# A change to a kernel

A Trainium2 kernel in Tile for eight cores. Each change is traced through the code before it is run; then its result is given, and at the end why.

## The inputs

From the reference program:

~~~python
kernel_name = 'mk_seq_preln_d1_jaxref_r4_6d8ef3'
~~~

The reference program's inputs, by name, type and shape, before any split over the cores:

~~~text
L0_attn_x: bfloat16 [8, 512, 512]
L0_attn_Wq: bfloat16 [512, 512]
L0_attn_Wk: bfloat16 [128, 512]
L0_attn_Wv: bfloat16 [128, 512]
L0_attn_memory: bfloat16 [128, 128]
L0_attn_memory_norm: bfloat16 [128, 1]
L0_attn_memory_weight: bfloat16 [1]
L0_ffn_router_w: bfloat16 [16, 512]
L0_ffn_e_bias: bfloat16 [16]
L0_ffn_gate_up_proj: bfloat16 [16, 384, 512]
L0_ffn_down_proj: bfloat16 [16, 512, 192]
L0_ffn_shared_gate_w: bfloat16 [192, 512]
L0_ffn_shared_up_w: bfloat16 [192, 512]
L0_ffn_shared_down_w: bfloat16 [512, 192]
~~~

## The kernel

This version passes the check below.

~~~python
from concourse import bass, mybir
from concourse.masks import make_identity
BF = mybir.dt.bfloat16
F32 = mybir.dt.float32
U32 = mybir.dt.uint32
I32 = mybir.dt.int32
ALU = mybir.AluOpType
ACT = mybir.ActivationFunctionType
AX = mybir.AxisListType
ET = mybir.EngineType
PSUM = bass.MemoryType.PSUM
NST = 4
EPS = 1e-5
class Plan:
    def __init__(self, caps):
        self.tasks = []
        self.free = {r: [0.0] * n for r, n in caps.items()}
    def add(self, eng, dur, fn, deps=(), prio=0.0, acq=(), rel=(), lag=None):
        t = dict(eng=eng, dur=dur, fn=fn, deps=[d for d in deps if d is not None], prio=prio, acq=acq, rel=rel,
                 lag=lag, end=None, n=len(self.tasks))
        self.tasks.append(t)
        return t
    def order(self, lat=0.25):
        todo, clock, done = list(self.tasks), {}, []
        while todo:
            best = {}
            for t in todo:
                if any(d["end"] is None for d in t["deps"]) or any(len(self.free[r]) < t["acq"].count(r) for r in t["acq"]):
                    continue
                at = clock.get(t["eng"], 0.0)
                for d in t["deps"]:
                    gap = d["lag"] if d["lag"] is not None else (0.07 if d["eng"] == t["eng"] else lat)
                    at = max(at, d["end"] + gap)
                for r in t["acq"]:
                    at = max(at, sorted(self.free[r])[t["acq"].count(r) - 1])
                best.setdefault(t["eng"], []).append((at, t))
            e = min(best, key=lambda k: min(a for a, _ in best[k]))
            first = min(a for a, _ in best[e])
            at, t = min(((a, t) for a, t in best[e] if a <= first + 0.03), key=lambda v: (v[1]["prio"], v[1]["n"]))
            for r in t["acq"]:
                self.free[r].remove(min(self.free[r]))
            t["end"] = at + t["dur"]
            t["at"] = at
            clock[t["eng"]] = t["end"]
            for r in t["rel"]:
                self.free[r].append(t["end"] + lat)
            todo.remove(t)
            done.append(t)
        return done
def input_shard_spec():
    ax = ("core_a", "core_b", "hbm")
    return {
        "L0_attn_x": (ax, None, None),
        "L0_ffn_gate_up_proj": (ax, None, None),
        "L0_ffn_down_proj": (ax, None, None),
    }
def kernel(tc, ins, outs):
    nc = tc.nc
    out = outs[0]
    x = ins["L0_attn_x"]
    with (
        tc.tile_pool(name="const", bufs=1) as cp,
        tc.tile_pool(name="work", bufs=2) as wp,
        tc.tile_pool(name="psum", bufs=1, space=PSUM) as pp,
        tc.tile_pool(name="dram", bufs=1, space=bass.MemoryType.DRAM) as dp,
    ):
        _body(tc, nc, ins, out, x, cp, wp, pp, dp)
def _body(tc, nc, ins, out, x, cp, wp, pp, dp):
    V, S, G, T = nc.vector, nc.scalar, nc.gpsimd, nc.tensor
    Eg = [cp.tile([128, 8, 1024], BF, name=f"Eg{j}") for j in range(3)]
    Ed = [cp.tile([128, 8, 512], BF, name=f"Ed{j}") for j in range(3)]
    outg = [dp.tile([8, 128, 512], BF, name=f"outg{s}") for s in range(NST - 1)]
    outl = [cp.tile([128, 8, 256], BF, name=f"outl{s}") for s in range(2)]
    with (
        tc.collective(
            replica_groups=[list(range(8))],
            shared_outs=[t[:] for t in Eg + Ed] + [t[:, :, :] for t in outg] + [t[:] for t in outl],
            sems=7 + NST,
        ) as cc,
        tc.manual_schedule(engines={ET.PE, ET.Activation, ET.DVE, ET.Pool}),
    ):
        sp_cm = tc.tile_pool(name="stage", bufs=1)
        sp = sp_cm.__enter__()
        pools = {}
        xin = cp.tile([128, NST, 512], BF, name="xin")
        for h in range(2):
            nc.sync.dma_start(out=xin[:, 2 * h:2 * h + 2, :],
                              in_=x[0, h * 256:(h + 1) * 256, :].rearrange("(s p) f -> p s f", p=128))
        wkv = sp.tile([128, 2, 512], BF, name="wkv")
        nc.scalar.dma_start(out=wkv[:, 0, :], in_=ins["L0_attn_Wk"][:, :])
        nc.scalar.dma_start(out=wkv[:, 1, :], in_=ins["L0_attn_Wv"][:, :])
        wq = sp.tile([128, 4, 512], BF, name="wq")
        nc.sync.dma_start(out=wq[:], in_=ins["L0_attn_Wq"].rearrange("(q p) h -> p q h", p=128))
        gup = ins["L0_ffn_gate_up_proj"]
        dwn = ins["L0_ffn_down_proj"]
        GU = sp.tile([128, 6, 512], BF, name="GU")
        Dn = sp.tile([128, 2, 4, 128], BF, name="Dn")
        Dt = sp.tile([128, 4, 128], BF, name="Dt")
        for e in range(2):
            ge = gup[e].rearrange("(a r) h -> r a h", a=2)
            nc.sync.dma_start(out=GU[:, 2 * e:2 * e + 2, :], in_=ge[0:128])
            de = dwn[e].rearrange("(b p) i -> p b i", p=128)
            nc.sync.dma_start(out=Dn[:, e], in_=de[:, :, 0:128])
            nc.sync.dma_start(out=Dt[:, :, 64 * e:64 * e + 64], in_=de[:, :, 128:192])
        for e in range(2):
            ge = gup[e].rearrange("(a r) h -> r a h", a=2)
            nc.sync.dma_start(out=GU[64 * e:64 * e + 64, 4:6, :], in_=ge[128:192])
        dum = cp.tile([128, 1], F32, name="dum")
        V.memset(dum[:], 0.0)
        S.activation(out=dum[:], in_=dum[:], func=ACT.Exp)
        ident = cp.tile([128, 128], BF, name="ident")
        make_identity(nc, ident[:])
        id32 = cp.tile([128, 128], F32, name="id32")
        G.tensor_copy(out=id32[:], in_=ident[:])
        mhalf = cp.tile([128, 4], F32, name="mhalf")
        G.memset(mhalf[:], -0.5)
        ones = cp.tile([128, 128], BF, name="ones")
        V.memset(ones[:], 1.0)
        on32 = cp.tile([128, 128], F32, name="on32")
        V.memset(on32[:], 1.0)
        wkT = cp.tile([128, 4, 128], BF, name="wkT")
        pid_ = cp.tile([128, 1], I32, name="pid_")
        G.iota(pid_[:], pattern=[[0, 1]], base=0, channel_multiplier=1)
        V.tensor_scalar(out=pid_[:], in0=pid_[:], scalar1=16, scalar2=None, op0=ALU.bitwise_and)
        msk = cp.tile([128, 2], F32, name="msk")
        V.tensor_copy(out=msk[:, 1:2], in_=pid_[:])
        V.tensor_scalar(out=msk[:, 0:1], in0=msk[:, 1:2], scalar1=-0.0625, scalar2=1.0, op0=ALU.mult, op1=ALU.add)
        V.tensor_scalar(out=msk[:, 1:2], in0=msk[:, 1:2], scalar1=0.0625, scalar2=None, op0=ALU.mult)
        vA = cp.tile([128, 4, 8, 17], BF, name="vA")
        G.memset(vA[:, :, :, 16:17], 1.0)
        mwb = cp.tile([128, 1], BF, name="mwb")
        nc.sync.dma_start(out=mwb[:], in_=ins["L0_attn_memory_weight"][:].partition_broadcast(128))
        memM = cp.tile([128, 128], BF, name="memM")
        nc.sync.dma_start(out=memM[:], in_=ins["L0_attn_memory"][:, :])
        nrm = cp.tile([128, 1], BF, name="nrm")
        nc.sync.dma_start(out=nrm[:], in_=ins["L0_attn_memory_norm"][:, :])
        SG = sp.tile([128, 4, 512], BF, name="SG")
        G.memset(SG[64:128, 2:4, :], 0.0)
        SD = sp.tile([128, 4, 256], BF, name="SD")
        G.memset(SD[:, :, 192:256], 0.0)
        for a, nm in ((0, "L0_ffn_shared_gate_w"), (1, "L0_ffn_shared_up_w")):
            nc.sync.dma_start(out=SG[:, a, :], in_=ins[nm][0:128, :])
            nc.sync.dma_start(out=SG[0:64, 2 + a, :], in_=ins[nm][128:192, :])
        nc.sync.dma_start(out=SD[:, :, 0:192], in_=ins["L0_ffn_shared_down_w"].rearrange("(b p) i -> p b i", p=128))
        rw = sp.tile([128, 512], BF, name="rw")
        G.memset(rw[:], 0.0)
        nc.sync.dma_start(out=rw[0:16, :], in_=ins["L0_ffn_router_w"][:, :])
        ebb = cp.tile([128, 16], BF, name="ebb")
        nc.sync.dma_start(out=ebb[:], in_=ins["L0_ffn_e_bias"][:].partition_broadcast(128))
        iota = cp.tile([128, 4, 16], F32, name="iota")
        G.iota(iota[:], pattern=[[0, 4], [1, 16]], base=0, channel_multiplier=0, allow_small_or_imprecise_dtypes=True)
        TAGS = ["gu", "y", "gu", "S", "pv", "S"]
        tpi = [0]
        def tp_psum(tags):
            tpi[0] += 1
            tag = tags[tpi[0] % len(tags)]
            return pp.tile([128, 4, 128], BF, name="tp", tag=tag, bufs=1 if tag in ("y", "pv") else 2)
        def tp4(dst, srcs, eng, tags=TAGS):
            ps = tp_psum(tags)
            for i, s_ in enumerate(srcs):
                T.transpose(ps[:, i, :], s_, ident[:])
            if dst is None:
                return ps
            if eng is V:
                V.tensor_copy(out=dst, in_=ps[:])
            else:
                S.copy(out=dst, in_=ps[:])
        def blk(t, n=4):
            return [t[:, 128 * k:128 * (k + 1)] for k in range(n)]
        ksum = cp.tile([128, 2], F32, name="ksum")
        jnk = wp.tile([128, 2, 512], BF, name="P", bufs=6)
        def centre(a):
            S.activation(out=jnk[:, a, :], in_=wkv[:, a, :], func=ACT.Copy, scale=-1.0 / 512,
                         accum_out=ksum[:, a:a + 1])
            S.activation(out=wkv[:, a, :], in_=wkv[:, a, :], func=ACT.Identity, bias=ksum[:, a:a + 1])
        centre(0)
        xT = cp.tile([128, 4, 512], BF, name="xT")
        mv = cp.tile([128, NST, 2], F32, name="mv")
        ve = cp.tile([128, NST], F32, name="ve")
        rs = cp.tile([128, NST], F32, name="rs")
        def stat(st):
            bs = wp.tile([128, 6], F32, name="bs")
            V.bn_stats(out=bs[:], in_=xin[:, st, :])
            V.bn_aggr(out=mv[:, st, :], in_=bs[:])
        def rstd(h):
            V.tensor_scalar(out=ve[:, 2 * h:2 * h + 2], in0=mv[:, 2 * h:2 * h + 2, 1], scalar1=EPS, scalar2=None,
                            op0=ALU.add)
            G.tensor_tensor(out=rs[:, 2 * h:2 * h + 2], in0=ve[:, 2 * h:2 * h + 2], in1=mhalf[:, 0:2], op=ALU.pow)
        def xtp(st, eng):
            tp4(xT[:, :, st * 128:(st + 1) * 128], blk(xin[:, st, :]), eng)
        for st in range(NST):
            xtp(st, S)
        stat(0)
        stat(1)
        rstd(0)
        stat(2)
        psk = tp4(wkT[:], blk(wkv[:, 0, :]), V)
        stat(3)
        rstd(1)
        wqT = cp.tile([128, 4, 4, 128], BF, name="wqT")
        tp4(wqT[:, 0], blk(wq[:, 0, :]), V)
        Rd = wp.tile([128, 2, 128], F32, name="Rd", bufs=1)
        V.tensor_scalar(out=Rd[:, 0, :], in0=id32[:], scalar1=mv[:, 0, 0:1], scalar2=None, op0=ALU.mult)
        V.tensor_scalar(out=Rd[:, 1, :], in0=id32[:], scalar1=rs[:, 0:1], scalar2=None, op0=ALU.mult)
        Rh = wp.tile([128, NST, 128], BF, name="Rh", bufs=1)
        for st in range(NST):
            S.activation(out=Rh[:, st, :], in_=ident[:], func=ACT.Copy, scale=rs[:, st:st + 1])
        mscr = dp.tile([2, NST, 128], F32, name="mscr")
        mrs = cp.tile([128, 2, 512], F32, name="mrs")
        nc.sync.dma_start(out=mscr[0].rearrange("s p -> p s"), in_=mv[:, :, 0])
        nc.sync.dma_start(out=mscr[1].rearrange("s p -> p s"), in_=rs[:])
        for a in range(2):
            nc.sync.dma_start(out=mrs[:, a, 128:512],
                              in_=mscr[a, 1:4].rearrange("s p -> (s p)").partition_broadcast(128))
        kps = pp.tile([128, 512], F32, name="prj", tag="S", bufs=2)
        for k in range(4):
            T.matmul(kps[:], lhsT=wkT[:, k, :], rhs=xT[:, k, :], start=(k == 0), stop=(k == 3))
        rsb = wp.tile([128, 512], F32, name="rsb", bufs=1)
        centre(1)
        rps = pp.tile([128, 512], F32, name="rsp", tag="y")
        T.matmul(rps[:], lhsT=ones[:], rhs=Rh[:].rearrange("p s t -> p (s t)"), start=True, stop=True)
        S.copy(out=rsb[:], in_=rps[:])
        mps = pp.tile([128, 2, 128], F32, name="qb", tag="S", bufs=2)
        T.matmul(mps[:], lhsT=on32[:], rhs=Rd[:], start=True, stop=True)
        S.copy(out=mrs[:, :, 0:128], in_=mps[:])
        nws = cp.tile([128, 4], F32, name="nws")
        wps = pp.tile([128, 4], F32, name="wsq", tag="y")
        kT = cp.tile([128, 2, 512], BF, name="kT")
        def nws_mm(q):
            for k in range(4):
                T.matmul(wps[:, q:q + 1], lhsT=wqT[:, q, k, :], rhs=ones[:, 0:1], start=(k == 0), stop=(k == 3))
        def nws_ev(qs):
            S.activation(out=nws[:, qs], in_=wps[:, qs], func=ACT.Copy, scale=-1.0)
        def k_ev(e):
            V.scalar_tensor_tensor(out=kT[:, e, :], in0=kps[:], scalar=msk[:, e:e + 1], in1=rsb[:], op0=ALU.mult,
                                   op1=ALU.mult)
        state = {}
        def q_mm(st, qs=(0, 1, 2, 3)):
            ss = slice(st * 128, (st + 1) * 128)
            if ("qp", st) not in state:
                state[("qp", st)] = pp.tile([128, 4, 128], F32, name="q", tag="gu", bufs=2)
            ps = state[("qp", st)]
            for q in qs:
                for k in range(4):
                    T.matmul(ps[:, q, :], lhsT=wqT[:, q, k, :], rhs=xT[:, k, ss], start=(k == 0), stop=(k == 3))
        def q_c(st, qs):
            ps = state[("qp", st)]
            ss = slice(st * 128, (st + 1) * 128)
            if qs[0] == 0:
                state[("qc", st)] = wp.tile([128, 4, 128], F32, name="qc", bufs=1)
                state[("qT", st)] = wp.tile([128, 4, 128], BF, name="qT")
            qc = state[("qc", st)]
            for q in qs:
                V.scalar_tensor_tensor(out=qc[:, q, :], in0=mrs[:, 0, ss], scalar=nws[:, q:q + 1], in1=ps[:, q, :],
                                       op0=ALU.mult, op1=ALU.add)
            n = len(qs)
            V.tensor_tensor(out=state[("qT", st)][:, qs[0]:qs[0] + n, :], in0=qc[:, qs[0]:qs[0] + n, :],
                            in1=mrs[:, 1:2, ss].to_broadcast([128, n, 128]), op=ALU.mult)
        def q_32(st):
            qc = state.pop(("qc", st))
            q32 = wp.tile([128, 4, 128], F32, name="q32", bufs=1)
            G.tensor_tensor(out=q32[:], in0=qc[:], in1=mrs[:, 1:2, st * 128:(st + 1) * 128].to_broadcast([128, 4, 128]),
                            op=ALU.mult)
            state[("q32", st)] = q32
        def sig_min(st):
            mn = wp.tile([128, 4, 128], F32, name="mn", bufs=1)
            V.tensor_scalar(out=mn[:], in0=state[("q32", st)][:], scalar1=0.0, scalar2=None, op0=ALU.min)
            state[("mn", st)] = mn
        def sig_act(st):
            mn = state[("mn", st)]
            e0 = wp.tile([128, 4, 128], F32, name="e0", bufs=1)
            S.activation(out=e0[:], in_=mn[:], func=ACT.Exp)
            S.activation(out=mn[:], in_=mn[:], func=ACT.Tanh, scale=0.5)
            state[("e0", st)] = e0
        def sig_u(st):
            mn = state[("mn", st)]
            V.scalar_tensor_tensor(out=mn[:], in0=state[("e0", st)][:], scalar=1.0, in1=mn[:], op0=ALU.add,
                                   op1=ALU.mult)
        def sig_s(st):
            e0 = state[("e0", st)]
            G.tensor_tensor(out=e0[:], in0=state[("mn", st)][:], in1=e0[:], op=ALU.subtract)
        def sig_fin(st):
            mn = state.pop(("mn", st))
            e0 = state.pop(("e0", st))
            q32 = state.pop(("q32", st))
            V.scalar_tensor_tensor(out=mn[:], in0=e0[:], scalar=3.0, in1=mn[:], op0=ALU.add, op1=ALU.mult)
            V.scalar_tensor_tensor(out=q32[:], in0=mn[:], scalar=0.5, in1=q32[:], op0=ALU.mult, op1=ALU.max)
            sgh = wp.tile([128, 4, 128], BF, name="sgh", bufs=1)
            V.tensor_copy(out=sgh[:], in_=q32[:])
            state[("sg", st)] = (sgh, q32)
        def sig_lo(st):
            sgh, sg = state[("sg", st)]
            sgl = wp.tile([128, 4, 128], BF, name="sgl", bufs=1)
            G.tensor_tensor(out=sgl[:], in0=sg[:], in1=sgh[:], op=ALU.subtract)
            state[("sgl", st)] = sgl
        def xa_den(st):
            sgh, sg = state[("sg", st)]
            dn = pp.tile([128, 4], F32, name="dn", tag="gu", bufs=2)
            for q in range(4):
                T.matmul(dn[:, q:q + 1], lhsT=sg[:, q, :], rhs=nrm32[:], start=True, stop=True)
            state[("dn", st)] = dn
        def xa_rd(st):
            rd = wp.tile([128, 4], F32, name="rd")
            V.reciprocal(out=rd[:], in_=state.pop(("dn", st))[:])
            V.tensor_scalar(out=rd[:], in0=rd[:], scalar1=wv[:, 0:1], scalar2=None, op0=ALU.mult)
            state[("rd", st)] = rd
        def xa_num(st):
            sgh, sg = state.pop(("sg", st))
            sgl = state.pop(("sgl", st))
            ps = pp.tile([128, 4, 128], F32, name="nm", tag="gu", bufs=2)
            for q in range(4):
                T.matmul(ps[:, q, :], lhsT=sgh[:, q, :], rhs=memM[:], start=True, stop=False)
                T.matmul(ps[:, q, :], lhsT=sgl[:, q, :], rhs=memM[:], start=False, stop=True)
            state[("nm", st)] = ps
        def xa_fin(st):
            ps = state.pop(("nm", st))
            rd = state.pop(("rd", st))
            xa = wp.tile([128, 512], F32, name="xa")
            for q in range(4):
                V.scalar_tensor_tensor(out=xa[:, 128 * q:128 * (q + 1)], in0=ps[:, q, :],
                                       scalar=rd[:, q:q + 1], in1=xin[:, st, 128 * q:128 * (q + 1)],
                                       op0=ALU.mult, op1=ALU.add)
            state[("xa", st)] = xa
        def qk(st, i, halves=(0, 1)):
            q, e = i // 2, i % 2
            qT = state[("qT", st)]
            sp = {h: pp.tile([128, 2, 512], F32, name="S", tag="S", bufs=2) for h in halves}
            for tt in range(4):
                for m in range(4):
                    if m // 2 not in sp:
                        continue
                    rows = slice(32 * m, 32 * m + 32)
                    T.matmul(sp[m // 2][:, m % 2, tt * 128:(tt + 1) * 128], lhsT=kT[rows, e, tt * 128:(tt + 1) * 128],
                             rhs=qT[rows, q, :], start=True, stop=True, tile_position=(32 * m, 0))
            state.setdefault(("S", st, i), {}).update(sp)
            state.setdefault(("P", st, i), [])
        def ex(st, i, half):
            P = wp.tile([128, 2, 512], BF, name="P", bufs=6)
            S.activation(out=P[:], in_=state[("S", st, i)][half][:], func=ACT.Exp, scale=0.25)
            state[("P", st, i)].append(P)
        def pv(st, i):
            q, e = i // 2, i % 2
            Ps = state.pop(("P", st, i))
            if e == 0:
                state["pv"] = pp.tile([128, 8, 17], F32, name="pv", tag="pv")
            pvt = state["pv"]
            for m in range(4):
                h = 2 * m + e
                for tt in range(4):
                    T.matmul(pvt[:, h, :], lhsT=Ps[m // 2][:, m % 2, tt * 128:(tt + 1) * 128], rhs=vA[:, tt, h, :],
                             start=(tt == 0), stop=(tt == 3))
            if e == 1:
                state[("pvt", st, q)] = pvt
        def pv_ev(st, q):
            pvt = state.pop(("pvt", st, q))
            if q == 0:
                state[("x2", st)] = wp.tile([128, 512], F32, name="x2", bufs=3)
            rc = wp.tile([128, 8, 1], F32, name="rc")
            V.reciprocal(out=rc[:], in_=pvt[:, :, 16:17])
            fs = slice(128 * q, 128 * (q + 1))
            V.tensor_tensor(out=state[("x2", st)][:, fs].rearrange("p (h d) -> p h d", h=8), in0=pvt[:, :, 0:16],
                            in1=rc[:].to_broadcast([128, 8, 16]), op=ALU.mult)
        def x2_add(st):
            x2 = state[("x2", st)]
            V.tensor_tensor(out=x2[:], in0=x2[:], in1=state.pop(("xa", st))[:], op=ALU.add)
            bs = wp.tile([128, 6], F32, name="bs")
            V.bn_stats(out=bs[:], in_=x2[:])
            m2 = wp.tile([128, 2], F32, name="m2")
            V.bn_aggr(out=m2[:], in_=bs[:])
            v2 = wp.tile([128, 1], F32, name="v2")
            V.tensor_scalar(out=v2[:], in0=m2[:, 1:2], scalar1=EPS, scalar2=None, op0=ALU.add)
            state[("ln2", st)] = (m2, v2)
        def ln_pow(st):
            m2, v2 = state[("ln2", st)]
            r2 = wp.tile([128, 1], F32, name="r2")
            G.tensor_tensor(out=r2[:], in0=v2[:], in1=mhalf[:, 0:1], op=ALU.pow)
            state[("r2", st)] = r2
        def ln_n(st):
            x2 = state[("x2", st)]
            m2, _ = state.pop(("ln2", st))
            r2 = state.pop(("r2", st))
            nh = wp.tile([128, 512], BF, name="nh", bufs=1)
            V.tensor_scalar(out=nh[:], in0=x2[:], scalar1=m2[:, 0:1], scalar2=r2[:, 0:1], op0=ALU.subtract,
                            op1=ALU.mult)
            n32 = wp.tile([128, 512], F32, name="n32", bufs=1)
            V.tensor_scalar(out=n32[:], in0=x2[:], scalar1=m2[:, 0:1], scalar2=r2[:, 0:1], op0=ALU.subtract,
                            op1=ALU.mult)
            nl = wp.tile([128, 512], BF, name="nl", bufs=1)
            V.tensor_tensor(out=nl[:], in0=n32[:], in1=nh[:], op=ALU.subtract)
            state[("n", st)] = (nh, nl)
        def x2_tp(st):
            nh, nl = state.pop(("n", st))
            ps = pp.tile([128, 8, 128], BF, name="x2tp", tag="gu", bufs=2)
            for i, src in enumerate((nh, nl)):
                for k in range(4):
                    T.transpose(ps[:, 4 * i + k, :], src[:, 128 * k:128 * (k + 1)], ident[:])
            state[("tp", st)] = ps
        def x2_ev(st):
            x2T = pools["w2"].tile([128, 8, 128], BF, name="x2T")
            V.tensor_copy(out=x2T[:], in_=state.pop(("tp", st))[:])
            state[("x2T", st)] = x2T
        def lg_mm(st):
            x2T = state[("x2T", st)]
            lg = pp.tile([128, 16], F32, name="lg", tag="gu", bufs=2)
            for i in range(8):
                T.matmul(lg[:], lhsT=x2T[:, i, :], rhs=rT[:, i % 4, 0:16], start=(i == 0), stop=(i == 7))
            state[("lg", st)] = lg
        def lg_tanh(st):
            th = wp.tile([128, 16], F32, name="th")
            S.activation(out=th[:], in_=state.pop(("lg", st))[:], func=ACT.Tanh, scale=0.5)
            state[("th", st)] = th
        def topk(st):
            th = state.pop(("th", st))
            sc = wp.tile([128, 16], F32, name="sc")
            V.tensor_scalar(out=sc[:], in0=th[:], scalar1=0.5, scalar2=0.5, op0=ALU.mult, op1=ALU.add)
            sel = wp.tile([128, 16], F32, name="sel")
            V.tensor_tensor(out=sel[:], in0=sc[:], in1=eb32[:], op=ALU.add)
            mx = wp.tile([128, 8], F32, name="mx")
            ix = wp.tile([128, 8], U32, name="ix")
            V.max_with_indices(out_max=mx[:], out_indices=ix[:], in_=sel[:])
            ixf = wp.tile([128, 4, 1], F32, name="ixf")
            V.tensor_copy(out=ixf[:, :, 0], in_=ix[:, 0:4])
            eq = wp.tile([128, 4, 16], F32, name="eq", bufs=1)
            V.tensor_tensor(out=eq[:], in0=iota[:], in1=ixf[:].to_broadcast([128, 4, 16]), op=ALU.is_equal)
            mk = wp.tile([128, 16], F32, name="mk")
            V.tensor_reduce(out=mk[:], in_=eq[:].rearrange("p a b -> p b a"), axis=AX.X, op=ALU.add)
            cm = wp.tile([128, 16], F32, name="cm")
            sm = wp.tile([128, 1], F32, name="sm")
            V.scalar_tensor_tensor(out=cm[:], in0=mk[:], scalar=1.0, in1=sc[:], op0=ALU.mult, op1=ALU.mult,
                                   accum_out=sm[:])
            V.tensor_scalar(out=sm[:], in0=sm[:], scalar1=1e-20, scalar2=None, op0=ALU.add)
            rr = wp.tile([128, 1], F32, name="rr")
            V.reciprocal(out=rr[:], in_=sm[:])
            cw = cws[st % 2]
            V.tensor_scalar(out=cw[:, 0:16].rearrange("p (j r) -> p r j", j=2),
                            in0=cm[:].rearrange("p (r j) -> p r j", j=2), scalar1=rr[:, 0:1], scalar2=0.5,
                            op0=ALU.mult, op1=ALU.mult)
        def c_tp(st):
            cps = pp.tile([128, 128], BF, name="ctp", tag="gu", bufs=2)
            T.transpose(cps[:], cws[st % 2][:], ident[:])
            state[("ctp", st)] = cps
        def c_ev(st):
            cs = wp.tile([16, 128], BF, name="cs")
            V.tensor_copy(out=cs[:], in_=state.pop(("ctp", st))[0:16, :])
            scr = dp.tile([16, 128], BF, name=f"scr{st}")
            nc.sync.dma_start(out=scr[:, :], in_=cs[:])
            cb = pools["w2"].tile([128, 24, 128], BF, name="cb")
            for j in range(2):
                nc.sync.dma_start(out=cb[:, 8 * j:8 * j + 8, :], in_=scr[8 * j:8 * j + 8, :].partition_broadcast(128))
            nc.sync.dma_start(out=cb[0:64, 16:24, :], in_=scr[0:8, :].partition_broadcast(64))
            nc.sync.dma_start(out=cb[64:128, 16:24, :], in_=scr[8:16, :].partition_broadcast(64))
            state[("cb", st)] = cb
        NBU = 8
        shw = [cp.tile([128, 3, 4, 128], BF, name=f"shw{j}") for j in range(2)]
        pairs = []
        for j in range(2):
            f = shw[j][:].rearrange("p a b c -> p (a b c)")
            pairs.append((f[:, 0:1024], f[:, 1024:1536], None))
        for j in range(3):
            for R in range(8):
                pairs.append((Eg[j][:, R, :], Ed[j][:, R, :], j * 8 + R))
        NB = len(pairs) // 2
        def moe_gu(st, b):
            x2T = state[("x2T", st)]
            gu = pp.tile([128, 2, 2, 128], F32, name="gu", tag="gu", bufs=2)
            for a in range(2):
                for i in range(2):
                    w = pairs[2 * b + i][0]
                    for k in range(4):
                        T.matmul(gu[:, i, a, :], lhsT=w[:, a * 512 + k * 128:a * 512 + (k + 1) * 128],
                                 rhs=x2T[:, k, :], start=(k == 0), stop=(k == 3))
            state[("gu", st, b)] = gu
        def moe_t(st, b):
            tt_ = pools["w2"].tile([128, 2, 128], BF, name="tt", bufs=3)
            S.activation(out=tt_[:], in_=state[("gu", st, b)][:, :, 0, :], func=ACT.Tanh, scale=0.5)
            state[("t", st, b)] = tt_
        def moe_A(st, b):
            gu = state.pop(("gu", st, b))
            A = pools["w2"].tile([128, 2, 128], BF, name="A", bufs=2)
            V.scalar_tensor_tensor(out=A[:], in0=state.pop(("t", st, b))[:], scalar=1.0, in1=gu[:, :, 0, :],
                                   op0=ALU.add, op1=ALU.mult)
            B = pools["w2"].tile([128, 2, 128], BF, name="B", bufs=NBU)
            V.tensor_tensor(out=B[:], in0=A[:], in1=gu[:, :, 1, :], op=ALU.mult)
            state[("B", st, b)] = B
        def moe_h(st, b):
            B = state.pop(("B", st, b))
            h = pools["w2"].tile([128, 2, 128], BF, name="h", bufs=14)
            ci = pairs[2 * b][2]
            if ci is None:
                V.tensor_scalar(out=h[:], in0=B[:], scalar1=0.5, scalar2=None, op0=ALU.mult)
            else:
                V.tensor_tensor(out=h[:], in0=B[:], in1=state[("cb", st)][:, ci:ci + 2, :], op=ALU.mult)
            state[("h", st, b)] = h
        def moe_dn(st, b, cs=slice(0, 512), last=True):
            if b == 0:
                state[("y", st, cs.start)] = pp.tile([128, 512], F32, name="y", tag="pv" if cs.start else "y")
            y = state[("y", st, cs.start)]
            h = state.pop(("h", st, b)) if last else state[("h", st, b)]
            for i in range(2):
                T.matmul(y[:, cs], lhsT=h[:, i, :], rhs=pairs[2 * b + i][1][:, cs], start=(b == 0 and i == 0),
                         stop=(b == NB - 1 and i == 1))
        def moe_out(st, cs=slice(0, 512)):
            o = pools["w2"].tile([128, 512], BF, name="o", bufs=1)
            V.tensor_tensor(out=o[:, cs], in0=state.pop(("y", st, cs.start))[:, cs], in1=state[("x2", st)][:, cs],
                            op=ALU.add)
            state[("o", st)] = o
        def moe_send(st, cs=slice(0, 512)):
            o = state.pop(("o", st))
            rows = slice(st * 128, (st + 1) * 128)
            if st < NST - 1:
                og = outg[st][:, :, :]
                inc = cc.remote_dma_broadcast_einops(og, o[:], remote_sem=cc.sems[6 + st], repeat="R p f -> S R p f")
                cc.wait_inc(cc.sems[6 + st], inc, acquire=[og])
                for r in range(0, 8, 2):
                    nc.sync.dma_start(out=out[r:r + 2, rows, :], in_=outg[st][r:r + 2, :, :])
            else:
                hf = cs.start // 256
                sem = cc.sems[6 + st + hf]
                inc = cc.remote_dma_broadcast_einops(outl[hf][:], o[:, cs], remote_sem=sem, repeat="R p f -> S p R f")
                cc.wait_inc(sem, inc, acquire=[outl[hf][:]])
                nc.sync.dma_start(out=out[:, rows, cs].rearrange("r p f -> p r f"), in_=outl[hf][:])
        nws_mm(0)
        nws_ev(slice(0, 1))
        q_mm(0, (0,))
        k_ev(0)
        q_c(0, [0])
        for q in range(1, 4):
            tp4(wqT[:, q], blk(wq[:, q, :]), (S, V, S)[q - 1], ["gu", "pv"])
        k_ev(1)
        qk(0, 0)
        for q in range(1, 4):
            nws_mm(q)
        q_mm(0, (1, 2, 3))
        nws_ev(slice(1, 4))
        ex(0, 0, 0)
        ex(0, 0, 1)
        q_c(0, [1, 2, 3])
        wvT = cp.tile([128, 4, 128], BF, name="wvT")
        wt = cp.tile([128, 1], F32, name="wt")
        wv = cp.tile([128, 1], F32, name="wv")
        w1m = cp.tile([128, 1], F32, name="w1m")
        vsc = cp.tile([128, NST], F32, name="vsc")
        nrm32 = cp.tile([128, 1], F32, name="nrm32")
        eb32 = cp.tile([128, 16], F32, name="eb32")
        cws = [cp.tile([128, 128], BF, name=f"cw{i}") for i in range(2)]
        rT = cp.tile([128, 4, 128], BF, name="rT")
        mines = [cp.tile([128, 3, 4, 128], BF, name=f"mine{j}") for j in range(3)]
        def w_tanh():
            S.activation(out=wt[:], in_=mwb[:], func=ACT.Tanh, scale=0.5)
        def w_prep():
            V.tensor_scalar(out=wv[:], in0=wt[:], scalar1=0.5, scalar2=0.5, op0=ALU.mult, op1=ALU.add)
            V.tensor_scalar(out=w1m[:], in0=wt[:], scalar1=-0.5, scalar2=0.5, op0=ALU.mult, op1=ALU.add)
            V.tensor_scalar(out=vsc[:], in0=rs[:], scalar1=w1m[:, 0:1], scalar2=None, op0=ALU.mult)
            V.tensor_copy(out=nrm32[:], in_=nrm[:])
            V.tensor_copy(out=eb32[:], in_=ebb[:])
        def v_mm(tts):
            if "psv" not in state:
                state["psv"] = pp.tile([128, 4, 128], F32, name="prjv", tag="y")
            psv = state["psv"]
            for tt in tts:
                for k in range(4):
                    T.matmul(psv[:, tt, :], lhsT=xT[:, k, tt * 128:(tt + 1) * 128], rhs=wvT[:, k, :],
                             start=(k == 0), stop=(k == 3))
        def v_ev():
            psv = state.pop("psv")
            for tt in range(4):
                V.tensor_scalar(out=vA[:, tt, :, 0:16], in0=psv[:, tt, :].rearrange("p (h d) -> p h d", h=8),
                                scalar1=vsc[:, tt:tt + 1], scalar2=None, op0=ALU.mult)
        MO = 120
        HALF = 12
        PVO = 20
        P = Plan({"S": 2, "gu": 2, "y": 1, "pv": 1, "P": 3, "h": 14, "x2": 3, "cb": 2, "xT": 2, "xa": 2, "qT": 2,
                  "q32": 1, "sg": 1, "n": 1, "o": 1, "Bu": NBU})
        A_ = P.add
        def tptask(dst, srcs, tag, prio, deps=(), d=0.3):
            box = []
            def pe():
                ps = pp.tile([128, 4, 128], BF, name="tp", tag=tag, bufs=1 if tag in ("y", "pv") else 2)
                for i, s_ in enumerate(srcs):
                    T.transpose(ps[:, i, :], s_, ident[:])
                box.append(ps)
            a = A_("PE", d, pe, deps, prio, acq=(tag,))
            a["stage"] = True
            return A_("DVE", 0.34, lambda: V.tensor_copy(out=dst, in_=box[0][:]), [a], prio, rel=(tag,))
        A_("ACT", 1.8, None, (), -100)
        wv1 = A_("ACT", 0.1, w_tanh, (), -80)
        wv2 = A_("DVE", 0.4, w_prep, [wv1], -80)
        tv = tptask(wvT[:], blk(wkv[:, 1, :]), "gu", -50)
        v1 = A_("PE", 0.55, lambda: v_mm((0, 1)), [tv], -50, acq=("y",))
        v1 = A_("PE", 0.55, lambda: v_mm((2, 3)), [v1], -50)
        v2 = A_("DVE", 1.05, v_ev, [v1, wv2], -50, rel=("y",))
        A_("Pool", 0.3, lambda: [G.memset(t[:], 0.0) for t in cws], (), 5)
        wsend, dma_prev = {}, None
        for j in range(3):
            m_ = mines[j]
            tg = [tptask(m_[:, a], blk(GU[:, 2 * j + a, :]), "gu", 30 + 10 * j) for a in range(2)]
            srcs = [Dn[:, j, b, :] for b in range(4)] if j < 2 else [Dt[:, b, :] for b in range(4)]
            td = tptask(m_[:, 2], srcs, "gu", 31 + 10 * j)
            def send(j=j, d=0):
                m2_ = mines[j][:].rearrange("p a b c -> p (a b c)")
                dst, src = ((Eg[j], m2_[:, 0:1024]), (Ed[j], m2_[:, 1024:1536]))[d]
                inc = cc.remote_dma_broadcast_einops(dst[:], src, remote_sem=cc.sems[2 * j + d],
                                                     repeat="R p f -> S p R f")
                cc.wait_inc(cc.sems[2 * j + d], inc, acquire=[dst[:]])
            sg_ = A_("Pool", 0.1, send, tg, 30 + 10 * j)
            sd_ = A_("Pool", 0.1, lambda j=j: send(j, 1), [td, sg_], 31 + 10 * j)
            g_ = A_("DMA", 6.0, None, [sg_], 30 + 10 * j, lag=2.0)
            d_ = A_("DMA", 3.0, None, [sd_], 31 + 10 * j, lag=2.0)
            wsend[j] = (g_, d_)
        shd = {}
        for j in range(2):
            for a in range(3):
                srcs = blk(SG[:, 2 * j + a, :]) if a < 2 else [SD[:, b, 128 * j:128 * (j + 1)] for b in range(4)]
                shd[j, a] = tptask(shw[j][:, a], srcs, "gu", 45 + j)
        trT = tptask(rT[:], blk(rw[:]), "gu", 44)
        qT, xaD = [None] * NST, [None] * NST
        mrD = A_("DMA", 0.1, None, (), -100, lag=8.0)
        for st in range(NST):
            pr = -60 + 100 * st if st else 45
            if st:
                a = A_("PE", 0.55, lambda st=st: q_mm(st, (0, 1)), [], pr, acq=("gu", "qT"))
                a = A_("PE", 0.55, lambda st=st: q_mm(st, (2, 3)), [a], -30)
                qT[st] = A_("DVE", 1.65, lambda st=st: q_c(st, [0, 1, 2, 3]), [a, mrD], -1, acq=("q32",),
                            rel=("gu",))
            a = A_("Pool", 1.15, lambda st=st: q_32(st), [qT[st]], pr, acq=("sg",))
            a = A_("DVE", 0.34, lambda st=st: sig_min(st), [a], pr)
            a = A_("ACT", 1.05, lambda st=st: sig_act(st), [a], pr - 1)
            a = A_("DVE", 0.61, lambda st=st: sig_u(st), [a], pr)
            a = A_("Pool", 1.25, lambda st=st: sig_s(st), [a], pr)
            a = A_("DVE", 1.85, lambda st=st: sig_fin(st), [a], pr, rel=("q32",) if st else ())
            dn = A_("PE", 0.25, lambda st=st: xa_den(st), [a], pr, acq=("gu",))
            r_ = A_("DVE", 0.2, lambda st=st: xa_rd(st), [dn, wv2], pr, rel=("gu",))
            lo = A_("Pool", 1.15, lambda st=st: sig_lo(st), [a], pr)
            nm = A_("PE", 0.53, lambda st=st: xa_num(st), [lo, dn], pr, acq=("gu",))
            xaD[st] = A_("DVE", 1.05, lambda st=st: xa_fin(st), [nm, r_], pr, acq=("xa",), rel=("gu", "sg"))
        prev_pv = pqk = pg = ph = None
        for st in range(NST):
            evs = []
            for i in range(8):
                n = 8 * st + i
                pr = 10 + 12.5 * n
                if 0 < n < HALF:
                    a = A_("PE", 0.5, lambda st=st, i=i: qk(st, i, (0,)), [qT[st], pqk], pr, acq=("S",))
                    e0 = A_("ACT", 0.91, lambda st=st, i=i: ex(st, i, 0), [a], pr, acq=("P",), rel=("S",))
                    a = A_("PE", 0.5, lambda st=st, i=i: qk(st, i, (1,)), [a], pr, acq=("S",))
                    e1 = A_("ACT", 0.91, lambda st=st, i=i: ex(st, i, 1), [a, e0], pr, rel=("S",))
                    pqk = a
                elif n:
                    a = A_("PE", 0.6, lambda st=st, i=i: qk(st, i), [qT[st], pqk], pr, acq=("S", "S"))
                    e0 = A_("ACT", 0.91, lambda st=st, i=i: ex(st, i, 0), [a], pr, acq=("P",), rel=("S",))
                    e1 = A_("ACT", 0.91, lambda st=st, i=i: ex(st, i, 1), [a, e0], pr, rel=("S",))
                    pqk = a
                else:
                    e1 = A_("ACT", 0.0, None, [], -99, acq=("P", ))
                p_ = A_("PE", 0.42, lambda st=st, i=i: pv(st, i), [e1, v2, prev_pv], pr + PVO,
                        acq=("pv",) if i % 2 == 0 else (), rel=("P",))
                prev_pv = p_
                if i % 2:
                    evs.append(A_("DVE", 0.33, lambda st=st, q=i // 2: pv_ev(st, q), [p_], -10, rel=("pv",),
                                  acq=("x2",) if i == 1 else ()))
            P0 = -5
            a = A_("DVE", 1.4, lambda st=st: x2_add(st), evs + [xaD[st]], P0, rel=("xa", "qT") if st else ("xa",))
            a = A_("Pool", 0.5, lambda st=st: ln_pow(st), [a], P0)
            a = A_("DVE", 1.3, lambda st=st: ln_n(st), [a], P0, acq=("n",))
            a = A_("PE", 0.55, lambda st=st: x2_tp(st), [a], P0, acq=("gu",))
            x2t = A_("DVE", 0.6, lambda st=st: x2_ev(st), [a], P0, acq=("xT",), rel=("gu", "n"))
            a = A_("PE", 0.25, lambda st=st: lg_mm(st), [x2t, trT], P0, acq=("gu",))
            a = A_("ACT", 0.07, lambda st=st: lg_tanh(st), [a], P0, rel=("gu",))
            a = A_("DVE", 1.2, lambda st=st: topk(st), [a], P0)
            a = A_("PE", 0.1, lambda st=st: c_tp(st), [a], P0, acq=("gu",))
            a = A_("DVE", 0.13, lambda st=st: c_ev(st), [a], P0, acq=("cb",), rel=("gu",))
            a = A_("DMA", 0.03, None, [a], P0, lag=2.2)
            cbD = A_("DMA", 2.4, None, [a], P0, lag=2.2)
            pd = None
            for b in range(NB):
                pr = 60 + MO + 100 * st + 100 * b / NB
                wg, wd = [], []
                for i in range(2):
                    pi = 2 * b + i
                    if pi < 2:
                        wg += [shd[pi, 0], shd[pi, 1]]
                        wd += [shd[pi, 2]]
                    else:
                        j = (pi - 2) // 8
                        wg.append(wsend[j][0])
                        wd.append(wsend[j][1])
                g = A_("PE", 1.06, lambda st=st, b=b: moe_gu(st, b), [x2t, pg] + wg, pr, acq=("gu", "Bu"))
                t = A_("ACT", 0.27, lambda st=st, b=b: moe_t(st, b), [g], -2)
                B = A_("DVE", 0.74, lambda st=st, b=b: moe_A(st, b), [t], 0, rel=("gu",))
                fin = st == NST - 1
                h = A_("DVE", 0.2, lambda st=st, b=b: moe_h(st, b), [B, ph] + ([cbD] if b else []), -0.5, acq=("h",),
                       rel=("Bu",))
                pg, ph = g, h
                cs = slice(0, 256) if fin else slice(0, 512)
                pd = A_("PE", 0.27 if fin else 0.53, lambda st=st, b=b, cs=cs, fin=fin: moe_dn(st, b, cs, not fin),
                        [h, pd] + wd, pr - 20, acq=("y",) if b == 0 else (),
                        rel=(() if fin else ("h",)) + (("cb", "xT") if b == NB - 1 else ()))
            o = A_("DVE", 0.33 if fin else 0.6, lambda st=st, cs=cs: moe_out(st, cs), [pd], -20, acq=("o",),
                   rel=("y",) + (() if fin else ("x2",)))
            A_("Pool", 0.1, lambda st=st, cs=cs: moe_send(st, cs), [o], -20, rel=("o",))
        cs = slice(256, 512)
        for b in range(NB):
            pd = A_("PE", 0.27, lambda b=b: moe_dn(NST - 1, b, cs, True), [pd], 2000, acq=("pv",) if b == 0 else ())
        o = A_("DVE", 0.33, lambda: moe_out(NST - 1, cs), [pd], -20, acq=("o",))
        A_("Pool", 0.1, lambda: moe_send(NST - 1, cs), [o], -20)
        seq = P.order()
        print("PLAN", max(t["end"] for t in seq), {e: round(sum(t["dur"] for t in seq if t["eng"] == e), 1) for e in ("PE", "ACT", "DVE", "Pool", "DMA")})
        last = max(i for i, t in enumerate(seq) if t.get("stage"))
        for i, t in enumerate(seq):
            if t["fn"] is not None:
                t["fn"]()
            if i == last:
                sp_cm.__exit__(None, None, None)
                w2_cm = tc.tile_pool(name="work2", bufs=2)
                pools["w2"] = w2_cm.__enter__()
        w2_cm.__exit__(None, None, None)
~~~

## The check

Each version is built for the chip and then run in the instruction-level simulator with its race detector on. The run must end, and the outputs must be finite and agree with the reference within bounds. A version can fail by a data race, a semaphore race, a deadlock, NaN or inf, wrong values, a read of memory that it has not written, or a refusal by the build. The simulator fills memory that was never written with NaN and refuses most reads of bytes that still belong to an earlier tile. Tile gives a tile its slot at its first write; tiles of one tag take their slots in the order in which the code first writes them, while other ready work may be reordered; a deadlock over slots is found when the kernel is built.

## Change 1, to the kernel above

~~~diff
--- before.py
+++ after.py
@@ -70,12 +70,13 @@
     Eg = [cp.tile([128, 8, 1024], BF, name=f"Eg{j}") for j in range(3)]
     Ed = [cp.tile([128, 8, 512], BF, name=f"Ed{j}") for j in range(3)]
     outg = [dp.tile([8, 128, 512], BF, name=f"outg{s}") for s in range(NST - 1)]
+    okA = cp.tile([128, 8, 4], F32, name="okA")
     outl = [cp.tile([128, 8, 256], BF, name=f"outl{s}") for s in range(2)]
     with (
         tc.collective(
             replica_groups=[list(range(8))],
-            shared_outs=[t[:] for t in Eg + Ed] + [t[:, :, :] for t in outg] + [t[:] for t in outl],
-            sems=7 + NST,
+            shared_outs=[t[:] for t in Eg + Ed] + [t[:, :, :] for t in outg] + [t[:] for t in outl] + [okA[:]],
+            sems=8 + NST,
         ) as cc,
         tc.manual_schedule(engines={ET.PE, ET.Activation, ET.DVE, ET.Pool}),
     ):
@@ -126,6 +127,10 @@
         V.tensor_copy(out=msk[:, 1:2], in_=pid_[:])
         V.tensor_scalar(out=msk[:, 0:1], in0=msk[:, 1:2], scalar1=-0.0625, scalar2=1.0, op0=ALU.mult, op1=ALU.add)
         V.tensor_scalar(out=msk[:, 1:2], in0=msk[:, 1:2], scalar1=0.0625, scalar2=None, op0=ALU.mult)
+        rcs = cp.tile([128, NST, 32], F32, name="rcs")
+        okM = cp.tile([128, 4], F32, name="okM")
+        okf = cp.tile([128, 1], F32, name="okf")
+        oki = cp.tile([128, 1], I32, name="oki")
         vA = cp.tile([128, 4, 8, 17], BF, name="vA")
         G.memset(vA[:, :, :, 16:17], 1.0)
         mwb = cp.tile([128, 1], BF, name="mwb")
@@ -355,11 +360,74 @@
             pvt = state.pop(("pvt", st, q))
             if q == 0:
                 state[("x2", st)] = wp.tile([128, 512], F32, name="x2", bufs=3)
-            rc = wp.tile([128, 8, 1], F32, name="rc")
-            V.reciprocal(out=rc[:], in_=pvt[:, :, 16:17])
+            rc = rcs[:, st, 8 * q:8 * q + 8].rearrange("p (h o) -> p h o", o=1)
+            V.reciprocal(out=rc, in_=pvt[:, :, 16:17])
             fs = slice(128 * q, 128 * (q + 1))
             V.tensor_tensor(out=state[("x2", st)][:, fs].rearrange("p (h d) -> p h d", h=8), in0=pvt[:, :, 0:16],
-                            in1=rc[:].to_broadcast([128, 8, 16]), op=ALU.mult)
+                            in1=rc.to_broadcast([128, 8, 16]), op=ALU.mult)
+        def ok_dve():
+            f = rcs[:].rearrange("p s c -> p (s c)")
+            ge = wp.tile([128, 128], F32, name="okge", bufs=1)
+            V.tensor_scalar(out=ge[:], in0=f, scalar1=1e-30, scalar2=None, op0=ALU.is_ge)
+            cnt = wp.tile([128, 1], F32, name="okc", bufs=1)
+            V.scalar_tensor_tensor(out=ge[:], in0=f, scalar=1e25, in1=ge[:], op0=ALU.is_le, op1=ALU.mult,
+                                   accum_out=cnt[:])
+            state["cnt"] = cnt
+        def ok_mm():
+            ps = pp.tile([128, 1], F32, name="okp", tag="gu", bufs=2)
+            T.matmul(ps[:], lhsT=on32[:], rhs=state["cnt"][:], start=True, stop=True)
+            state["okp"] = ps
+        def ok_ev():
+            V.tensor_copy(out=okM[:], in_=state.pop("okp")[:].to_broadcast([128, 4]))
+        def ok_send():
+            sem = cc.sems[7 + NST]
+            inc = cc.remote_dma_broadcast_einops(okA[:], okM[:], remote_sem=sem, repeat="R p f -> S p R f")
+            cc.wait_inc(sem, inc, acquire=[okA[:]])
+        def ok_fin():
+            V.tensor_reduce(out=okf[:], in_=okA[:].rearrange("p r f -> p (r f)"), axis=AX.X, op=ALU.min)
+            V.tensor_copy(out=oki[:], in_=okf[:])
+        def safe_attn(st):
+            for q in range(4):
+                pvt = pp.tile([128, 8, 17], F32, name="pv", tag="pv")
+                for h in range(8):
+                    m, e = h // 2, h % 2
+                    rows = slice(32 * m, 32 * m + 32)
+                    sp_ = pp.tile([128, 2, 512], F32, name="S", tag="S", bufs=2)
+                    T.matmul(sp_[:, 0, :], lhsT=state[("qT", st)][rows, q, :], rhs=kT[rows, e, :], start=True,
+                             stop=True, tile_position=(32 * m, 0))
+                    mx = wp.tile([128, 1], F32, name="smx")
+                    V.tensor_reduce(out=mx[:], in_=sp_[:, 0, :], axis=AX.X, op=ALU.max)
+                    V.tensor_scalar(out=mx[:], in0=mx[:], scalar1=-0.25, scalar2=None, op0=ALU.mult)
+                    Pr = wp.tile([128, 2, 512], BF, name="P", bufs=6)
+                    S.activation(out=Pr[:, 0, :], in_=sp_[:, 0, :], func=ACT.Exp, scale=0.25, bias=mx[:])
+                    ps = pp.tile([128, 4, 128], BF, name="tp", tag="gu", bufs=2)
+                    for tt in range(4):
+                        T.transpose(ps[:, tt, :], Pr[:, 0, tt * 128:(tt + 1) * 128], ident[:])
+                    V.tensor_copy(out=Pr[:, 1, :].rearrange("p (a b) -> p a b", a=4), in_=ps[:])
+                    for tt in range(4):
+                        T.matmul(pvt[:, h, :], lhsT=Pr[:, 1, tt * 128:(tt + 1) * 128], rhs=vA[:, tt, h, :],
+                                 start=(tt == 0), stop=(tt == 3))
+                state[("pvt", st, q)] = pvt
+                pv_ev(st, q)
+        def safe_all():
+            state.clear()
+            for st in range(NST):
+                q_mm(st)
+                q_c(st, [0, 1, 2, 3])
+                for f in (q_32, sig_min, sig_act, sig_u, sig_s, sig_fin, xa_den, xa_rd, sig_lo, xa_num, xa_fin,
+                          safe_attn, x2_add, ln_pow, ln_n, x2_tp, x2_ev, lg_mm, lg_tanh, topk, c_tp, c_ev):
+                    f(st)
+                fin = st == NST - 1
+                for cs in ((slice(0, 256), slice(256, 512)) if fin else (slice(0, 512),)):
+                    for b in range(NB):
+                        if cs.start == 0:
+                            moe_gu(st, b)
+                            moe_t(st, b)
+                            moe_A(st, b)
+                            moe_h(st, b)
+                        moe_dn(st, b, cs, cs.stop == 512)
+                    moe_out(st, cs)
+                    moe_send(st, cs)
         def x2_add(st):
             x2 = state[("x2", st)]
             V.tensor_tensor(out=x2[:], in0=x2[:], in1=state.pop(("xa", st))[:], op=ALU.add)
@@ -698,13 +766,17 @@
             o = A_("DVE", 0.33 if fin else 0.6, lambda st=st, cs=cs: moe_out(st, cs), [pd], -20, acq=("o",),
                    rel=("y",) + (() if fin else ("x2",)))
             A_("Pool", 0.1, lambda st=st, cs=cs: moe_send(st, cs), [o], -20, rel=("o",))
+        a = A_("DVE", 0.5, ok_dve, evs, 100)
+        a = A_("PE", 0.1, ok_mm, [a], 100, acq=("gu",))
+        a = A_("DVE", 0.1, ok_ev, [a], 100, rel=("gu",))
+        a = A_("Pool", 0.1, ok_send, [a], 100, lag=4.0)
+        A_("DVE", 0.2, ok_fin, [a], 100)
         cs = slice(256, 512)
         for b in range(NB):
             pd = A_("PE", 0.27, lambda b=b: moe_dn(NST - 1, b, cs, True), [pd], 2000, acq=("pv",) if b == 0 else ())
         o = A_("DVE", 0.33, lambda: moe_out(NST - 1, cs), [pd], -20, acq=("o",))
         A_("Pool", 0.1, lambda: moe_send(NST - 1, cs), [o], -20)
         seq = P.order()
-        print("PLAN", max(t["end"] for t in seq), {e: round(sum(t["dur"] for t in seq if t["eng"] == e), 1) for e in ("PE", "ACT", "DVE", "Pool", "DMA")})
         last = max(i for i, t in enumerate(seq) if t.get("stage"))
         for i, t in enumerate(seq):
             if t["fn"] is not None:
@@ -713,4 +785,7 @@
                 sp_cm.__exit__(None, None, None)
                 w2_cm = tc.tile_pool(name="work2", bufs=2)
                 pools["w2"] = w2_cm.__enter__()
+        okv = nc.values_load(oki[0:1, 0:1], min_val=0, max_val=16384)
+        with tc.If(okv < 16384):
+            safe_all()
         w2_cm.__exit__(None, None, None)
~~~

### Trace

1. Hunks in order.
 - `okA` [128,8,4] F32 is added to the const pool and to `shared_outs`; `sems` goes from 11 to 12.
 - `rcs` [128,4,32] F32, `okM`, `okf` and `oki` are added to the const pool.
 - `pv_ev` writes its reciprocals into `rcs` instead of a rotating `rc`.
 - New functions: `ok_dve`, `ok_mm` (PSUM tag "gu"), `ok_ev`, `ok_send` (semaphore 7+NST), `ok_fin`, `safe_attn` (tags "S", "pv", "gu", "P") and `safe_all`.
 - `values_load` and `tc.If(okv < 16384): safe_all()` follow the plan.

2. Semaphore indices. Sends use `2 * j + d`, which is 0..5. `6 + st` for st 0..2 is 6, 7, 8. The last stage uses `6 + st + hf`, which is 9 and 10. `cc.sems[7 + NST]` is 11, the last of 12. No other send increments 11, so its wait cannot be met by another stream.

3. Reciprocals. `rcs[:, st, 8 * q:8 * q + 8]` viewed as [128,8,1] matches `pvt[:, :, 16:17]`. First trip st=0,q=0 writes columns 0..7; a middle trip st=1,q=2 writes 16..23 of row 1; the last, st=3,q=3, writes 24..31 of row 3. The 16 trips fill all 128 floats per partition. The next DVE multiply reads the same slice, and Tile adds that wait. Removing the two-slot `rc` removes only its slot reuse wait.

4. Could `ok_dve` be emitted before some `pv_ev`, and so read NaN? Its dependencies are `evs`, the list left by st=3. The `prev_pv` chain orders all `pv` tasks, and each even `pv` acquires the single "pv" token, which the preceding `pv_ev` releases. An earlier stage's `pv_ev` is therefore planned before the last ones. All of `rcs` is written before it is read.

5. The count. `is_ge` 1e-30 gives 0 or 1 into `ge`; the second operation takes `is_le` 1e25 times `ge`, in place at equal indices, summing into `cnt`. With every reciprocal in range, `cnt` is 128 per partition. The fp32 ones matmul gives 128·128 = 16384 in all partitions, exact in fp32. The immediates are normal fp32 numbers. All inputs start at partition 0, so no cross-quadrant pair arises.

6. PSUM. `okp` is a [128,1] fp32 tile of tag "gu". `ok_mm` acquires a plan "gu" token and `ok_ev` releases it, so the plan's count agrees with the two slots. `ok_ev` is a DVE read of PSUM writing F32 to SBUF, a legal path. GpSimd touches no PSUM here: `ok_send` reads `okM` in SBUF. The banks stay at S 4, gu 2, y 1, pv 1, that is 8.

7. The exchange. `okM` is [128,4] and `okA` [128,8,4], so `R p f -> S p R f` has the same form as `Ed`. Each of eight senders fills one R block, and `ok_fin` reads `okA` only after `cc.wait_inc(sem, inc, acquire=[okA[:]])`. The payload is 16 bytes per partition; the Trainium skill makes transfers under 512 B slow, not illegal. Can a DVE queue blocked at `ok_fin` hang the cores? For its flag data each core's `ok_send` needs only its own `ok_ev`, issued on DVE before `ok_fin`. No flag waits for another core's flag.

8. The branch condition. `tensor_reduce` with min over 32 values gives 16384, then the copy converts it to int32. `min_val=0, max_val=16384` bounds it. Every core sees the same eight blocks, so all take the same side. A reciprocal out of range needs a softmax sum above 1e30 or below 1e-25; nothing printed suggests that for these inputs, though their scale is not shown.

9. Build of `safe_all`, which is emitted even if skipped. `state.clear()` makes `q_mm` allocate afresh. It reads `xT`, `wqT`, `kT`, `vA`, `mrs`, `nws`, `wv`, `rT` and `Eg`/`Ed`, all const tiles with their own slots; nothing from the closed "stage" pool. "work2" is still open.

10. Shapes in `safe_attn`. lhsT [32,128] and rhs [32,512] give [128,512], one bank. `bias=mx[:]` is [128,1]. Four transposes of BF into a BF tile fill 1 KiB of a bank, copied to `Pr[:, 1, :]`. The product with `vA[:, tt, h, :]` gives [128,17]. h = 2m+e agrees with `pv`. Each head's group closes before the next head's `start`, so clearing bits in the "pv" bank loses no open sum.

11. Slots in the branch. Is there a cycle? Per head one "S", one "P" and one "gu" tile are finished before the next head needs more; "pv" is held for eight heads and read by `pv_ev`. For MoE, NB = 26/2 = 13, and `h` has 14 slots, so the last stage holds 13 until its second pass. `cs.stop == 512` pops only on that pass. `y` uses tag "y" then "pv", after `safe_attn` is done. Code order is itself a feasible order.

12. Could a second send into `outg` overwrite a peer's block still being copied to `out`? The flag is sent before those copies finish, so the taken branch depends on the handshake in `cc`, whose lines are not printed. With 16384 that branch does not run. How `cc` accounts for sends in a skipped branch is likewise unseen.

13. Space. Const is about 123 KB, work about 46 KB, work2 about 31 KB, against roughly 213 KB. The additions are near 1.3 KB, far from the limit.

14. Weighing. No printed line gives a certain fault. The riskiest new access is the DVE read of `okA`, closed by `acquire=[okA[:]]` on its own semaphore 11. The remaining risk lies in sends under `tc.If`, as a hang or a refusal by the build. The forecast is a pass with the fallback skipped.

Verdict before the run: it passes the check (chance of passing: 66 in 100).

### Result

The version passed the check.

## Why change 1 passed

A near version deadlocked:

~~~text
concourse.bass_interp.DeadlockException: Deadlock detected!
Tile tp_536 (needed by I-537, InstMatmult from kernel.py::647) is waiting for a slot of tag 'gu' of pool 'psum' (bufs=2); all of that tag's slots are held by q_295, q_524.
If the tiles on a line above must be live at the same time, raise bufs= for their tag or give some of them another tag.
Core 0, ins I-538, InstMatmult from kernel.py::647 deadlocked waiting for instruction I-537, InstMatmult from kernel.py::647 to start in instruction I-538
Core 0, ins I-539, InstMatmult from kernel.py::647 deadlocked waiting for instruction I-538, InstMatmult from kernel.py::647 to start in instruction I-539
[cut]
~~~

From that version to this one:

~~~diff
--- before.py
+++ after.py
@@ -411,4 +411,5 @@
                 pv_ev(st, q)
         def safe_all():
+            state.clear()
             for st in range(NST):
                 q_mm(st)
~~~

The risk sits in `q_mm`. It allocates only under `if ("qp", st) not in state`, and no printed line pops `("qp", st)`: `q_c` only reads it. When `safe_all` is traced, `state` therefore still holds the main path's `q` tiles for all four stages. `state.clear()` drops those keys, so `q_mm(st)` in the branch makes a new `q` tile and each old one ends at its `q_c`.

The near version lacks only that line. There `q_mm(st)` in the branch writes the old tiles again, which extends their lives past the whole plan. Tag `gu` has `bufs=2`, and the message says all its slots "are held by q_295, q_524" while `tp_536` waits. Only `q_mm` names a tile `q`, and without the clear the branch makes no new one, so these are two main-path `q` tiles, the first of them stage 0's. The waiting transposes come earlier in code order than the branch that would let the slots go, so the wait never ends, whichever way the branch condition would come out at run time.

The rule comes from the code and the message: a tile keeps its slot until its last traced access, skipped arms included. Tile finds this while building, so that version gives no program. The kernel before change 1 has the same unpopped key but never calls `q_mm` again for a finished stage. The fallback's own values were likely not run.

On a chip. No chip run of this version is shown, and a pass in the simulator leaves that open.

The trace in hindsight. The forecast was right. Step 9 decided it with "`state.clear()` makes `q_mm` allocate afresh", but it did not say that without this line the old `q` tiles would keep both `gu` slots; step 14 placed the remaining risk elsewhere, in sends under `tc.If`. 

Step 12 left open how sends in a skipped arm are counted. The settled rule is that the join pads an arm up to the largest total, and the run ended. Its other doubt, an `outg` block rewritten while still being copied, belongs to the taken arm: likely not run. Step 8 noted that the input scale is not shown; the pass does not print which arm ran.

To carry over. When a change calls tile-allocating helpers a second time in a fallback arm, check every cached tile handle they look up: a stale one extends the old tile's life to the arm and can exhaust its tag's slots, even if the arm never runs.
